# Reordered attention-aggregation pipeline (aggregation one group behind, deeper one-hot and gather buffering in reused SBUF) and earlier expert-input transposes

A Trainium2 kernel in raw Bass, reviewed for correctness before it was run.

## The reference

~~~python
import numpy as np
import jax
import jax.numpy as jnp
def _softmax(x, axis=-1):
    return jax.nn.softmax(x, axis=axis)
def _gelu(x):
    return jax.nn.gelu(x, approximate=True)
def _silu(x):
    return jax.nn.silu(x)
def _sigmoid(x):
    return jax.nn.sigmoid(x)
def _layernorm(x, axis=-1, eps=1e-05):
    m = jnp.mean(x, axis=axis, keepdims=True)
    v = jnp.var(x, axis=axis, keepdims=True)
    return (x - m) / jnp.sqrt(v + eps)
def _scatter_add(tgt, idx, src, axis=0):
    return tgt.at[idx].add(src)
def _segment_sum(src, seg, n):
    return jax.ops.segment_sum(src, seg, n)
kernel_name = 'mk_gnn_ffn_d1_gnn_r16_91088a'
def setup_inputs(seed: int=0):
    np.random.seed(seed)
    _w = jnp.asarray
    def _rec_inputs():
        import jax
        import jax.numpy as jnp
        _gk = jax.random.key(seed)
        x = -0.0002117 + 1 * jax.random.normal(jax.random.fold_in(_gk, 1), (6250, 256), jnp.float32)
        src = jax.random.randint(jax.random.fold_in(_gk, 2), (100000,), 0, 6250, jnp.int32)
        dst = jnp.minimum((6250 * jax.random.uniform(jax.random.fold_in(_gk, 3), (100000,)) ** 2.0).astype(jnp.int32), 99999)
        _o = jnp.argsort(dst, stable=True)
        src = src[_o]
        dst = dst[_o]
        return (x, src, dst)
    x, src, dst = _rec_inputs()
    def _L0_gnn_setup():
        import jax, jax.numpy as jnp
        import numpy as np
        N = 6250
        E = 100000
        H, F_IN, F_OUT = (8, 256, 32)
        key = jax.random.key(seed)
        k1, k2, k3, k4, k5 = jax.random.split(key, 5)
        x = jax.random.normal(k1, (N, F_IN), dtype=jnp.float32)
        edge_index = jax.random.randint(k2, (2, E), 0, N, dtype=jnp.int64)
        W = jax.random.normal(k3, (H, F_IN, F_OUT), dtype=jnp.float32) * (1.0 / np.sqrt(F_IN))
        a_src = jax.random.normal(k4, (H, F_OUT, 1), dtype=jnp.float32) * 0.1
        a_dst = jax.random.normal(k5, (H, F_OUT, 1), dtype=jnp.float32) * 0.1
        return {'x': x, 'edge_index': edge_index, 'W': W, 'a_src': a_src, 'a_dst': a_dst}
    _L0_gnn_all = _L0_gnn_setup()
    _L0_gnn_in = {k: v for k, v in _L0_gnn_all.items() if k in ('W', 'a_src', 'a_dst')}
    del _L0_gnn_all
    def _L0_ffn_setup():
        import jax, jax.numpy as jnp
        import numpy as np
        B, S, H, F, E, K = (8, 256, 256, 512, 16, 2)
        EPS = 1e-05
        key = jax.random.key(seed)
        ks = jax.random.split(key, 9)
        sc = 0.02
        return {'x': jax.random.normal(ks[0], (B, S, H), dtype=jnp.float32), 'gate_w': jax.random.normal(ks[1], (H, E), dtype=jnp.float32) * sc, 'gate_b': jnp.zeros((E,), dtype=jnp.float32), 'w1': jax.random.normal(ks[2], (E, H, F), dtype=jnp.float32) * sc, 'b1': jnp.zeros((E, F), dtype=jnp.float32), 'w2': jax.random.normal(ks[3], (E, F, H), dtype=jnp.float32) * sc, 'b2': jnp.zeros((E, H), dtype=jnp.float32), 'gamma': jnp.ones((H,), dtype=jnp.float32), 'beta': jnp.zeros((H,), dtype=jnp.float32)}
    _L0_ffn_all = _L0_ffn_setup()
    _L0_ffn_in = {k: v for k, v in _L0_ffn_all.items() if k in ('gate_w', 'gate_b', 'w1', 'b1', 'w2', 'b2', 'gamma', 'beta')}
    del _L0_ffn_all
    return {'x': x, 'src': src, 'dst': dst, 'L0_gnn_W': _L0_gnn_in['W'], 'L0_gnn_a_src': _L0_gnn_in['a_src'], 'L0_gnn_a_dst': _L0_gnn_in['a_dst'], 'L0_ffn_gate_w': _L0_ffn_in['gate_w'], 'L0_ffn_gate_b': _L0_ffn_in['gate_b'], 'L0_ffn_w1': _L0_ffn_in['w1'], 'L0_ffn_b1': _L0_ffn_in['b1'], 'L0_ffn_w2': _L0_ffn_in['w2'], 'L0_ffn_b2': _L0_ffn_in['b2'], 'L0_ffn_gamma': _L0_ffn_in['gamma'], 'L0_ffn_beta': _L0_ffn_in['beta']}
def reference(x, src, dst, L0_gnn_W, L0_gnn_a_src, L0_gnn_a_dst, L0_ffn_gate_w, L0_ffn_gate_b, L0_ffn_w1, L0_ffn_b1, L0_ffn_w2, L0_ffn_b2, L0_ffn_gamma, L0_ffn_beta):
    import jax
    import jax.numpy as jnp
    def _L0_gnn_ref(x, edge_index, W, a_src, a_dst):
        import jax, jax.numpy as jnp
        import numpy as np
        N = 6250
        E = 100000
        H, F_IN, F_OUT = (8, 256, 32)
        src, dst = (edge_index[0], edge_index[1])
        h = jnp.einsum('ni,hio->hno', x, W)
        attn_src = jnp.einsum('hno,ho->hn', h, a_src[..., 0])
        attn_dst = jnp.einsum('hno,ho->hn', h, a_dst[..., 0])
        edge_attn = jax.nn.leaky_relu(attn_src[:, src] + attn_dst[:, dst], negative_slope=0.2)
        edge_attn_exp = jnp.exp(edge_attn - jnp.max(edge_attn))
        attn_sum = jax.ops.segment_sum(edge_attn_exp.T, dst, num_segments=N)
        attn_norm = edge_attn_exp / (attn_sum[dst].T + 1e-10)
        weighted_h = attn_norm[..., None] * h[:, src]
        out = jax.ops.segment_sum(weighted_h.transpose(1, 0, 2), dst, num_segments=N)
        out = out.reshape(N, H * F_OUT)
        return out + x
    def _L0_ffn_ref(x, gate_w, gate_b, w1, b1, w2, b2, gamma, beta):
        import jax, jax.numpy as jnp
        import numpy as np
        B, S, H, F, E, K = (8, 256, 256, 512, 16, 2)
        EPS = 1e-05
        gate_logits = x @ gate_w + gate_b
        topk_vals, topk_idx = jax.lax.top_k(gate_logits, K)
        topk_w = jax.nn.softmax(topk_vals, axis=-1)
        h = jax.nn.relu(jnp.einsum('bsh,ehf->bsef', x, w1) + b1)
        expert_out = jnp.einsum('bsef,efh->bseh', h, w2) + b2
        sel = jnp.take_along_axis(expert_out, topk_idx[:, :, :, None], axis=2)
        moe = jnp.sum(topk_w[..., None] * sel, axis=2)
        y = x + moe
        mu = jnp.mean(y, axis=-1, keepdims=True)
        var = jnp.var(y, axis=-1, keepdims=True)
        return (y - mu) / jnp.sqrt(var + EPS) * gamma + beta
    edge_index = jnp.stack([src, dst])
    x = x + _L0_gnn_ref(_layernorm(x, axis=-1), edge_index, L0_gnn_W, L0_gnn_a_src, L0_gnn_a_dst)
    x = x + _L0_ffn_ref(_layernorm(x, axis=-1)[None], L0_ffn_gate_w, L0_ffn_gate_b, L0_ffn_w1, L0_ffn_b1, L0_ffn_w2, L0_ffn_b2, L0_ffn_gamma, L0_ffn_beta)[0]
    return x
_drawn_inputs = setup_inputs
def setup_inputs(seed=0):
    import zlib
    import numpy as np
    out = dict(_drawn_inputs(seed))
    spreads = {'L0_ffn_gate_b': (0.0, 0.348),
     'L0_ffn_b1': (0.0, 0.8),
     'L0_ffn_b2': (0.0, 0.328),
     'L0_ffn_gamma': (1.0, 0.2),
     'L0_ffn_beta': (0.0, 0.1)}
    factors = {'L0_ffn_w1': 2.763}
    for name, (base, spread) in spreads.items():
        noise = np.random.default_rng([zlib.crc32(name.encode()), seed]).standard_normal(out[name].shape)
        drawn = base * np.exp(spread * noise) if base else spread * noise
        out[name] = jnp.asarray(drawn.astype(out[name].dtype))
    for name, factor in factors.items():
        out[name] = (out[name] * factor).astype(out[name].dtype)
    return out
~~~

## The kernel before

This version passed the check below.

Parts that the change does not touch are left out, as marked.

~~~python
from contextlib import ExitStack
import concourse.bass as bass
from concourse import mybir
from concourse.alu_op_type import AluOpType as ALU
ACT = mybir.ActivationFunctionType
AXIS_FREE = mybir.AxisListType.X
F32 = mybir.dt.float32
I32 = mybir.dt.int32
U32 = mybir.dt.uint32
P = 128
NODES = 6250
EDGES = 100000
HEADS, F_IN, F_OUT = 8, 256, 32
EXPERTS, HIDDEN, TOP_K = 16, 512, 2
LN_EPS = 1e-5
SUM_EPS = 1e-10
SLOPE = 0.2
FAR_BELOW = -1e30
EXP_TOP = 80.0
TILES = -(-NODES // P)
LAST_ROWS = NODES - (TILES - 1) * P
CHUNKS = -(-EDGES // P)
GROUP = 8
GROUPS = -(-(CHUNKS + TILES - 1) // GROUP)
STEPS = GROUPS * GROUP
STEP_BLOCKS = -(-STEPS // P)
ROW = F_IN + HEADS
AD = HEADS + 1
BATCH = 7
BATCHES = TILES // BATCH
SLOT_TILES = (NODES * TOP_K + EXPERTS * (P - 1)) // P
BLOCKS = EXPERTS * TILES
NO_ROW = 1 << 20
KC = F_IN // P
FC = HIDDEN // P
assert TILES % BATCH == 0 and SLOT_TILES <= P and ROW <= 512
class Marks:
    def __init__(self):
# ... lines 39 to 42 left out
class Queue:
    def __init__(self, marks, sem):
        self.marks, self.sem, self.count, self.items = marks, sem, 0, []
    def do(self, emit, name=None):
        if name is not None:
            self.count += 1
            self.marks.put(name, self.sem, self.count)
        self.items.append(("do", emit, self.sem if name is not None else None))
    def dma(self, emit, counter, name):
        counter[1] += 16
        if name is not None:
            self.marks.put(name, counter[0], counter[1])
        self.items.append(("dma", emit, counter[0]))
    def wait(self, *names):
        for name in names:
            self.items.append(("wait", name, None))
    def emit(self, eng):
        passed = {}
# ... lines 61 to 70 left out
def build_program(nc, x, src, dst, w_gnn, a_src, a_dst, gate_w, gate_b, w1, b1, w2, b2, gamma, beta, out):
    ctx = ExitStack()
    with ctx:
        ctx.enter_context(nc.allow_non_contiguous_dma(reason="one dst per chunk, few and small"))
        def sb(name, shape, dt=F32):
            return ctx.enter_context(nc.sbuf_tensor(name, shape, dt))
        def dram(name, shape, dt=F32):
            return nc.dram_tensor(name, shape, dt, kind="Internal").ap()
        def sem(name):
            return ctx.enter_context(nc.semaphore(name))
        def counter(name):
            return [sem(name), 0]
        node_rows = dram("node_rows", [TILES * P, ROW])
        x_plus_xn = dram("x_plus_xn", [TILES * P, F_IN])
        x1_beta = dram("x1_beta", [TILES * P, F_IN])
# ... lines 86 to 90 left out
        region0 = sb("region0", [P, EXPERTS * KC * HIDDEN])
        region1 = sb("region1", [P, EXPERTS * FC * F_IN])
        region2 = sb("region2", [P, 7 * 1024 + 512])
        region3 = sb("region3", [P, 2 * STEPS + 24 * P])
        x_all = region0[:, 0:TILES * F_IN].rearrange("p (t f) -> p t f", f=F_IN)
        w1_sb = region0[:, :]
        w2_sb = region1[:, :]
        acc = region1[:, 0:TILES * ROW]
        acc_t = acc.rearrange("p (t c) -> p t c", c=ROW)
        over_chunks = region1[:, 0:10 * CHUNKS].rearrange("p (n c) -> p n c", c=CHUNKS)
        first_bc, delta_bc, iota_chunk, junk = [over_chunks[:, n, :] for n in range(4)]
        row_a, row_b, row_c, row_d = [over_chunks[0:1, n, :] for n in range(4, 8)]
        ends_i = over_chunks[0:1, 8:10, :].bitcast(I32)
        blank = region1[0:BLOCKS // BATCH, 10 * CHUNKS:10 * CHUNKS + BATCH * P].bitcast(I32)
        behind = TILES * ROW
        def next_behind(parts, width):
            nonlocal behind
            behind += width
            return region1[0:parts, behind - width:behind]
        rows_i = next_behind(P, 4 * P).rearrange("p (s m) -> p s m", m=P).bitcast(I32)
        rows_f = next_behind(P, 4 * P).rearrange("p (s m) -> p s m", m=P)
        w_cat = next_behind(P, KC * (ROW + HEADS)).rearrange("p (c m) -> p c m", c=KC)
        a_bc = next_behind(P, 2 * F_IN).rearrange("p (n f) -> p n f", n=2)
        b1_rows = next_behind(EXPERTS, HIDDEN)
        pad_i = next_behind(1, 2 * P).bitcast(I32)
        assert behind <= EXPERTS * FC * F_IN
        dloc = region3[:, 0:STEPS]
        src_idx = region3[:, STEPS:2 * STEPS].bitcast(U32)
        oh_base = 2 * STEPS
        onehot = region3[:, oh_base:oh_base + 16 * P].rearrange("p (s m) -> p s m", m=P)
        onehot_t = region3[:, oh_base + 16 * P:oh_base + 24 * P].rearrange("p (s m) -> p s m", m=P)
        b2_bc = region3[:, 0:EXPERTS * F_IN]
        cut = [0, TILES * EXPERTS, TILES * 8, TILES * 8, (TILES + 1) * EXPERTS]
        logits, top_v, top_i, base = [
            region3[:, sum(cut[:n + 1]):sum(cut[:n + 2])].rearrange("p (t e) -> p t e", e=e)
            for n, e in enumerate((EXPERTS, 8, 8, EXPERTS))]
        top_i = top_i.bitcast(U32)
        iota_row_i = sb("iota_row_i", [P, P], I32)
        iota_row = sb("iota_row", [P, P])
        iota_col_i = sb("iota_col_i", [P, 1], I32)
        iota_col = sb("iota_col", [P, 1])
        ident = sb("ident", [P, P])
        before = sb("before", [P, P])
        ones = sb("ones", [P, P])
        kcol_i = sb("kcol_i", [P, STEP_BLOCKS], I32)
        kcol = sb("kcol", [P, STEP_BLOCKS])
        step_c = sb("step_c", [P, STEP_BLOCKS])
        step_ci = sb("step_ci", [P, STEP_BLOCKS], U32)
        step_d = sb("step_d", [P, STEP_BLOCKS])
        step_t = sb("step_t", [P, STEP_BLOCKS])
        step_t128 = sb("step_t128", [P, STEP_BLOCKS])
        step_tc = sb("step_tc", [P, STEP_BLOCKS])
        tile_row = sb("tile_row", [1, STEP_BLOCKS * P], I32)
        tfirst = sb("tfirst", [1, GROUPS])
        tile_base = sb("tile_base", [P, TILES, AD])
        stats = sb("stats", [P, BATCH, 6])
# ... lines 147 to 150 left out
        shift = sb("shift", [P, TILES])
        neg_max = sb("neg_max", [P, GROUPS + 1])
        run_max = sb("run_max", [1, GROUPS + 1])
        fall = sb("fall", [P, GROUPS])
        z = sb("z", [P, 2, GROUP, HEADS])
        cap = sb("cap", [P, 2, GROUP])
        zmax = sb("zmax", [P, 2])
        gmax = sb("gmax", [1, 2])
        late = sb("late", [P, GROUPS])
        late_min = sb("late_min", [P, 1])
        eps_row = sb("eps_row", [1, P])
        eps_bc = sb("eps_bc", [P, TILES])
        rsum = sb("rsum", [P, TILES, HEADS])
        gate_sb = sb("gate_sb", [P, KC, EXPERTS])
        gate_b_sb = sb("gate_b_sb", [1, EXPERTS])
# ... lines 166 to 188 left out
        token_u = sb("token_u", [P, P], U32)
        b1_col = sb("b1_col", [P, FC, EXPERTS])
        gamma_bc = sb("gamma_bc", [P, F_IN])
        beta_bc = sb("beta_bc", [P, F_IN])
        bank = [ctx.enter_context(nc.psum_tensor(f"bank{i}", [P, 512], F32)) for i in range(8)]
        marks = Marks()
        V = Queue(marks, sem("vector_done"))
        S = Queue(marks, sem("scalar_done"))
        T = Queue(marks, sem("tensor_done"))
        G = Queue(marks, sem("pool_done"))
        D = Queue(marks, sem("sync_done"))
        def copy_s(out_, in_):
            return lambda e: e.activation(out_, in_, ACT.Copy)
        ld = {n: counter(f"ld_{n}") for n in ("dstcopy", "srccopy", "ends", "wg", "gate", "b1")}
        D.dma(lambda e: e.dma_start(dst_pad[0:EDGES].rearrange("(a b) -> a b", a=16),
                                    dst.rearrange("(a b) -> a b", a=16)), ld["dstcopy"], None)
# ... lines 205 to 212 left out
        for c in range(KC):
            D.dma(lambda e, c=c: e.dma_start(w_cat[:, c, 0:F_IN].rearrange("p (h o) -> p h o", o=F_OUT),
                                             w_gnn[:, c * P:(c + 1) * P, :].rearrange("h p o -> p h o")),
                  ld["wg"], None)
# ... lines 217 to 307 left out
        for b in range(STEP_BLOCKS):
            V.do(lambda e, b=b: e.scalar_tensor_tensor(junk, iota_chunk, step_c[:, b:b + 1], delta_bc,
                                                       ALU.is_equal, ALU.mult,
                                                       accum_out=step_d[:, b:b + 1]), ("delta", b))
            V.wait(("delta", b))
        V.do(lambda e: e.tensor_tensor(step_t[:, :], step_d[:, :], kcol[:, :], ALU.add), "step_t")
        V.wait("step_t")
# ... lines 315 to 317 left out
        for n, col in enumerate((step_tc, step_t)):
            for b in range(STEP_BLOCKS):
                T.do(lambda e, n=n, b=b, col=col: e.transpose(
                    bank[2 * n + b // 4][0:1, (b % 4) * P:(b % 4 + 1) * P], col[:, b:b + 1], ident[:, :]),
                    ("tile_tr", n, b))
        V.wait(("tile_tr", 0, STEP_BLOCKS - 1))
        V.do(lambda e: e.tensor_copy(tile_row[:, 0:512], bank[0][0:1, :]))
        V.do(lambda e: e.tensor_copy(tile_row[:, 512:STEP_BLOCKS * P], bank[1][0:1, 0:STEP_BLOCKS * P - 512]),
             "tile_row")
        V.wait(("tile_tr", 1, STEP_BLOCKS - 1))
        half = 512 // GROUP
        V.do(lambda e: e.tensor_copy(tfirst[:, 0:half], bank[2][0:1, 0:512:GROUP]))
# ... lines 330 to 332 left out
        for b in range(STEP_BLOCKS):
            if b == 0:
                G.wait("step_ci", "src_pad", "dst_pad")
            for n, table in enumerate((src_pad, dst_pad)):
# ... lines 337 to 339 left out
                G.dma(lambda e, b=b, slot=slot, table=table: e.indirect_dma_start(
                    rows_i[:, slot, :], None, table.rearrange("(c e) -> c e", e=P),
                    bass.IndirectOffsetOnAxis(step_ci[:, b:b + 1], 0)), rows_d[slot], ("rows", b, n))
        G.wait(("delta", STEP_BLOCKS - 1), "tfirst", ("chunk_bc", 1, 1), "table0")
        G.do(lambda e: e.memset(acc, 0.0), "acc0")
        for b in range(STEP_BLOCKS):
            for n in range(2):
                slot = 2 * (b % 2) + n
                V.wait(("rows", b, n))
                if b >= 2:
                    V.wait(("rows_tr", b - 2, n))
# ... lines 351 to 383 left out
        h_out = [counter(f"h_out{i}") for i in range(2)]
        s_out = [counter(f"s_out{i}") for i in range(4)]
        def rstd_of(tag, t0, n):
            V.wait((tag, "aggr", t0 + n - 1))
# ... lines 388 to 398 left out
        H_GROUP = 4
# ... lines 400 to 406 left out
        for t in range(TILES):
# ... lines 408 to 425 left out
            if t == 0:
                T.wait(("rows_sb", STEP_BLOCKS - 1, 1))
            if t >= 2:
                T.wait(("A_xt", t - 2))
            for c in range(KC):
                T.do(lambda e, t=t, c=c, s4=s4: e.transpose(
                    bank[t % 2][:, c * P:(c + 1) * P], xn_buf[:, s4, c * P:(c + 1) * P], ident[:, :]),
                    ("A_tr", t) if c == KC - 1 else None)
            S.wait(("A_tr", t))
# ... lines 435 to 437 left out
            def a_matmul(t):
# ... lines 439 to 442 left out
                for c in range(KC):
                    T.do(lambda e, t=t, c=c, s4=s4: e.matmul(
                        bank[2 + t % 2][:, 0:ROW + HEADS], xt_buf[:, s4, c * P:(c + 1) * P], w_cat[:, c, :],
                        start=(c == 0), stop=(c == KC - 1)), ("A_mm", t) if c == KC - 1 else None)
                s8 = t % 8
                S.wait(("A_mm", t))
                if t >= 8 and t % H_GROUP == 0:
                    S.wait(("h_out", t // H_GROUP - 2))
                S.do(copy_s(h_buf[:, s8, :], bank[2 + t % 2][:, 0:ROW]), ("A_h", t))
                S.do(copy_s(tile_base[:, t, 0:HEADS], bank[2 + t % 2][:, ROW:ROW + HEADS]), ("A_ad", t))
                if t % H_GROUP == H_GROUP - 1 or t == TILES - 1:
                    g = t // H_GROUP
                    n = t % H_GROUP + 1
                    D.wait(("A_h", t))
                    D.dma(lambda e, g=g, n=n: e.dma_start(
                        node_rows[g * H_GROUP * P:(g * H_GROUP + n) * P, :].rearrange("(t p) c -> p t c", p=P),
                        h_buf[:, (g % 2) * H_GROUP:(g % 2) * H_GROUP + n, :]), h_out[g % 2], ("h_out", g))
            if t >= 1:
                a_matmul(t - 1)
        a_matmul(TILES - 1)
        H_OUTS = (TILES - 1) // H_GROUP + 1
        T.wait("b1", ("A_h", TILES - 1), ("A_ad", TILES - 1))
        for f in range(FC):
            T.do(lambda e, f=f: e.transpose(bank[7][:, f * EXPERTS:(f + 1) * EXPERTS],
                                            b1_rows[:, f * P:(f + 1) * P], ident[0:EXPERTS, 0:EXPERTS]),
                 ("b1_tr", f))
        S.wait(("b1_tr", FC - 1))
        S.do(copy_s(b1_col[:, :, :].rearrange("p c e -> p (c e)"), bank[7][:, 0:FC * EXPERTS]), "b1_col")
        w1_ld = counter("ld_w1")
        D.wait(("A_xn", TILES - 1), ("A_s", TILES - 1))
        for e0 in range(0, EXPERTS, 4):
            for c in range(KC):
                D.dma(lambda e, e0=e0, c=c: e.dma_start(
                    w1_sb.rearrange("p (x c f) -> p x c f", c=KC, f=HIDDEN)[:, e0:e0 + 4, c, :],
                    w1[e0:e0 + 4, c * P:(c + 1) * P, :].rearrange("x p f -> p x f")), w1_ld,
                    "w1" if e0 + 4 == EXPERTS and c == KC - 1 else None)
        gathered = region2[:, 0:3 * GROUP * ROW].rearrange("p (s j c) -> p s j c", s=3, c=ROW)
        row_in = [counter(f"row_in{i}") for i in range(3)]
        for g in range(GROUPS):
            if g == 0:
                for i in (H_OUTS - 2, H_OUTS - 1):
                    G.wait(("h_out", i))
                G.wait(("rows_sb", STEP_BLOCKS - 1, 0))
                for t in range(TILES - 4, TILES):
                    G.wait(("s_out", t))
                G.wait(("A_mm", TILES - 1))
            if g >= 3:
                G.wait(("agg", g - 3, GROUP - 1))
            for j in range(GROUP):
                k = g * GROUP + j
                G.dma(lambda e, g=g, j=j, k=k: e.indirect_dma_start(
                    gathered[:, g % 3, j, :], None, node_rows,
                    bass.IndirectOffsetOnAxis(src_idx[:, k:k + 1], 0)), row_in[g % 3],
                    ("row_in", g) if j == GROUP - 1 else None)
        TR_BANKS, Z_BANKS, M_BANK, AGG_BANKS = (0, 1), (2, 3), 4, (5, 6, 7)
        def b_onehot(g):
            if g == 0:
                V.wait(("rows_sb", STEP_BLOCKS - 1, 1))
            if g >= 2:
                V.wait(("agg", g - 2, GROUP - 1))
            for j in range(GROUP):
                k = g * GROUP + j
                V.do(lambda e, g=g, j=j, k=k: e.tensor_scalar(
                    onehot[:, (g % 2) * GROUP + j, :], iota_row[:, :], dloc[:, k:k + 1], None, ALU.is_equal),
                    ("onehot", g, j) if j % 4 == 3 else None)
        def b_transposes(g):
            for half in range(2):
                T.wait(("onehot", g, half * 4 + 3))
                if g >= 1:
                    T.wait(("oh_t", g - 1, half))
                for j in range(half * 4, half * 4 + 4):
                    T.do(lambda e, g=g, j=j, half=half: e.transpose(
                        bank[TR_BANKS[half]][:, (j % 4) * P:(j % 4 + 1) * P],
                        onehot[:, (g % 2) * GROUP + j, :], ident[:, :]),
                        ("oh_tr", g, half) if j % 4 == 3 else None)
                S.wait(("oh_tr", g, half))
                if g >= 1:
                    S.wait(("ad_mm", g - 1))
                S.do(copy_s(onehot_t[:, half * 4:half * 4 + 4, :].rearrange("p s m -> p (s m)"),
                            bank[TR_BANKS[half]][:, :]), ("oh_t", g, half))
        def b_attn_dst(g):
            T.wait(("oh_t", g, 1))
            if g == 0:
                T.wait("tile_row", "inits", ("A_ad", TILES - 1))
            if g >= 2:
                T.wait(("z_add", g - 2), ("cap", g - 2))
            def emit(e, g=g):
                _, tiles = nc.values_load_multi_w_load_instructions(
                    tile_row[0:1, g * GROUP:(g + 1) * GROUP], engines=[mybir.EngineType.PE], min_val=0,
                    max_val=TILES - 1, skip_runtime_bounds_check_because="the value was clamped on chip")
                flat = tile_base[:, :, :].rearrange("p t c -> p (t c)")
                for j in range(GROUP):
                    ins = e.matmul(bank[Z_BANKS[g % 2]][:, j * AD:(j + 1) * AD], onehot_t[:, j, :],
                                   flat[:, bass.ds(tiles[j] * AD, AD)], start=True, stop=True)
                return ins
            T.do(emit, ("ad_mm", g))
            S.wait(("ad_mm", g))
            if g >= 2:
                S.wait(("z_cap", g - 2))
            S.do(lambda e, g=g: e.activation(
                cap[:, g % 2, :],
                bank[Z_BANKS[g % 2]][:, 0:GROUP * AD].rearrange("p (j c) -> p j c", c=AD)[:, :, HEADS],
                ACT.Copy, bias=FAR_BELOW, scale=-2.0 * FAR_BELOW), ("cap", g))
        def b_logits(g):
            zg = z[:, g % 2, :, :]
            V.wait(("row_in", g), ("cap", g))
            if g >= 2:
                V.wait(("p", g - 2))
            V.do(lambda e: e.tensor_tensor(
                zg, bank[Z_BANKS[g % 2]][:, 0:GROUP * AD].rearrange("p (j c) -> p j c", c=AD)[:, :, 0:HEADS],
                gathered[:, g % 3, :, F_IN:ROW], ALU.add), ("z_add", g))
            V.wait(("z_add", g))
            V.do(lambda e: e.scalar_tensor_tensor(zg, zg, SLOPE, zg, ALU.mult, ALU.max), ("z_relu", g))
            V.wait(("z_relu", g), ("cap", g))
            V.do(lambda e: e.tensor_tensor(zg, zg, cap[:, g % 2, :].unsqueeze(2).broadcast_to(
                [P, GROUP, HEADS]), ALU.min), ("z_cap", g))
            V.wait(("z_cap", g))
            if g >= 2:
                V.wait(("max_tr", g - 2))
            V.do(lambda e: e.tensor_reduce(zmax[:, g % 2:g % 2 + 1], zg.rearrange("p j h -> p (j h)"),
                                           AXIS_FREE, ALU.max), ("zmax", g))
        def b_max_tr(g):
            T.wait(("zmax", g))
            if g >= 1:
                T.wait(("gmax", g - 1))
            T.do(lambda e: e.transpose(bank[M_BANK][0:1, 0:P], zmax[:, g % 2:g % 2 + 1], ident[:, :]),
                 ("max_tr", g))
        def b_max(g):
            V.wait(("max_tr", g))
            V.do(lambda e: e.tensor_reduce(gmax[:, g % 2:g % 2 + 1], bank[M_BANK][0:1, 0:P], AXIS_FREE,
                                           ALU.max), ("gmax", g))
            V.wait(("gmax", g))
            V.do(lambda e: e.tensor_tensor(run_max[:, g + 1:g + 2], run_max[:, g:g + 1],
                                           gmax[:, g % 2:g % 2 + 1], ALU.max), ("run_max", g))
        def b_max_bc(g):
            T.wait(("run_max", g))
            if g >= 1:
                T.wait(("neg_max", g - 1))
            T.do(lambda e: e.matmul(bank[M_BANK][:, P + 8:P + 9], ones[0:1, :], run_max[:, g + 1:g + 2],
                                    start=True, stop=True), ("max_bc", g))
        def b_exp(g):
            S.wait(("max_bc", g))
            S.do(lambda e: e.activation(neg_max[:, g + 1:g + 2], bank[M_BANK][:, P + 8:P + 9], ACT.Copy,
                                        scale=-1.0), ("neg_max", g))
            S.wait(("neg_max", g), ("z_cap", g))
            S.do(lambda e: e.activation(gathered[:, g % 3, :, F_IN:ROW], z[:, g % 2, :, :], ACT.Exp,
                                        bias=neg_max[:, g + 1:g + 2]), ("p", g))
            S.do(lambda e: e.activation(fall[:, g:g + 1], neg_max[:, g:g + 1], ACT.Exp, scale=-1.0,
                                        bias=neg_max[:, g + 1:g + 2]), ("fall", g))
        def b_weigh(g):
            V.wait(("p", g))
            for half in range(2):
                js = slice(half * 4, half * 4 + 4)
                hv = gathered[:, g % 3, js, 0:F_IN].rearrange("p j (h o) -> p j h o", o=F_OUT)
                pv = gathered[:, g % 3, js, F_IN:ROW].unsqueeze(3).broadcast_to([P, 4, HEADS, F_OUT])
                V.do(lambda e, hv=hv, pv=pv: e.tensor_tensor(hv, hv, pv, ALU.mult), ("weigh", g, half))
        def b_aggregate(g):
            for j in range(GROUP):
                k = g * GROUP + j
                T.wait(("weigh", g, j // 4))
                if k >= 3:
                    T.wait(("add", (k - 3) // GROUP, (k - 3) % GROUP))
                T.do(lambda e, g=g, j=j, k=k: e.matmul(
                    bank[AGG_BANKS[k % 3]][:, 0:ROW], onehot[:, (g % 2) * GROUP + j, :],
                    gathered[:, g % 3, j, :], start=True, stop=True), ("agg", g, j))
        def b_add(g):
            V.wait(("fall", g))
            if g == 0:
                V.wait("acc0", "tile_row", "t_done")
            regs = {}
            def load(e, g=g):
                _, regs[g] = nc.values_load_multi_w_load_instructions(
                    tile_row[0:1, g * GROUP:(g + 1) * GROUP], engines=[mybir.EngineType.DVE], min_val=0,
                    max_val=TILES - 1, skip_runtime_bounds_check_because="the value was clamped on chip")
            V.do(load)
            for j in range(GROUP):
                k = g * GROUP + j
                V.wait(("agg", g, j))
                if k >= 1:
                    V.wait(("add", (k - 1) // GROUP, (k - 1) % GROUP))
                def emit(e, g=g, j=j, k=k):
                    rows = acc[:, bass.ds(regs[g][j] * ROW, ROW)]
                    new = bank[AGG_BANKS[k % 3]][:, 0:ROW]
                    if j == 0:
                        return e.scalar_tensor_tensor(rows, rows, fall[:, g:g + 1], new, ALU.mult, ALU.add)
                    return e.tensor_tensor(rows, rows, new, ALU.add)
                V.do(emit, ("add", g, j))
        V.wait(("delta", STEP_BLOCKS - 1))
        V.do(lambda e: e.memset(zmax[:, :], FAR_BELOW), "t_done")
        b_onehot(0)
        b_transposes(0)
        b_attn_dst(0)
        for g in range(GROUPS):
            b_logits(g)
            b_max_tr(g)
            if g >= 1:
                b_add(g - 1)
            b_max(g)
            b_max_bc(g)
            b_exp(g)
            if g + 1 < GROUPS:
                b_onehot(g + 1)
                b_transposes(g + 1)
                b_attn_dst(g + 1)
            b_weigh(g)
            b_aggregate(g)
        b_add(GROUPS - 1)
        LAST = ("add", GROUPS - 1, GROUP - 1)
        T.wait("tfirst", LAST)
        T.do(lambda e: e.matmul(bank[0][:, 0:GROUPS], ones[0:1, :], tfirst[:, :], start=True, stop=True),
             "tfirst_bc")
        V.wait("tfirst_bc", ("neg_max", GROUPS - 1))
        V.do(lambda e: e.tensor_scalar(late[:, :], bank[0][:, 0:GROUPS], iota_col[:, :], -FAR_BELOW,
                                       ALU.is_gt, ALU.mult), "late")
        V.wait("late")
        V.do(lambda e: e.tensor_tensor(late[:, :], late[:, :], neg_max[:, 1:GROUPS + 1], ALU.add), "late2")
        V.wait("late2")
        V.do(lambda e: e.tensor_reduce(late_min[:, :], late[:, :], AXIS_FREE, ALU.min), "late_min")
        V.wait("late_min")
        V.do(lambda e: e.tensor_scalar(late_min[:, :], late_min[:, :], neg_max[:, GROUPS:GROUPS + 1], EXP_TOP,
                                       ALU.subtract, ALU.min), "late3")
        S.wait("late3")
        S.do(lambda e: e.activation(late_min[:, :], late_min[:, :], ACT.Exp), "late4")
        T.wait("late4", "late")
        T.do(lambda e: e.transpose(bank[0][0:1, 0:P], late_min[:, :], ident[:, :]), "eps_tr")
        V.wait("eps_tr")
        V.do(lambda e: e.tensor_scalar(eps_row[:, :], bank[0][0:1, 0:P], SUM_EPS, None, ALU.mult), "eps_row")
        T.wait("eps_row")
        T.do(lambda e: e.matmul(bank[1][:, 0:TILES], ones[0:1, :], eps_row[:, 0:TILES], start=True, stop=True),
             "eps_bc")
        V.wait("eps_bc")
        V.do(lambda e: e.tensor_copy(eps_bc[:, :], bank[1][:, 0:TILES]), "eps")
        V.wait("eps", LAST)
        V.do(lambda e: e.tensor_tensor(rsum[:, :, :], acc_t[:, :, F_IN:ROW],
                                       eps_bc[:, :].unsqueeze(2).broadcast_to([P, TILES, HEADS]), ALU.add),
             "sums")
        V.wait("sums")
        V.do(lambda e: e.reciprocal(rsum[:, :, :], rsum[:, :, :]), "rsum")
        V.do(lambda e: e.tensor_scalar(base[:, 0, :], iota_row[:, 0:EXPERTS], float(TILES * P), None, ALU.mult),
             "base0")
        s_all = region2[:, 0:2 * BATCH * F_IN].rearrange("p (s t f) -> p s t f", s=2, f=F_IN)
        y_all = region2[:, 2 * BATCH * F_IN:4 * BATCH * F_IN].rearrange("p (s t f) -> p s t f", s=2, f=F_IN)
        yt_buf = region2[:, 4 * BATCH * F_IN:4 * BATCH * F_IN + 2 * F_IN].rearrange("p (s f) -> p s f", f=F_IN)
        s_in = [counter(f"s_in{i}") for i in range(2)]
        y_out = [counter(f"y_out{i}") for i in range(2)]
        x1_out = [counter(f"x1_out{i}") for i in range(2)]
        table_dma = counter("table_dma")
        w2_ld = counter("ld_w2")
        w2_at = 0
        def rows_of(table, q):
            return table[q * BATCH * P:(q + 1) * BATCH * P, :].rearrange("(t p) f -> p t f", p=P)
        def c_load(q):
            if q == 0:
                D.wait(("agg", GROUPS - 1, GROUP - 1))
            if q >= 2:
                D.wait(("x1_out", q - 2))
            D.dma(lambda e: e.dma_start(s_all[:, q % 2, :, :], rows_of(x_plus_xn, q)), s_in[q % 2], ("s_in", q))
        def c_residual(q):
            for t in range(q * BATCH, (q + 1) * BATCH):
                hv = acc_t[:, t, 0:F_IN].rearrange("p (h o) -> p h o", o=F_OUT)
                if t == 0:
                    V.wait("rsum")
                V.do(lambda e, t=t, hv=hv: e.tensor_tensor(
                    hv, hv, rsum[:, t, :].unsqueeze(2).broadcast_to([P, HEADS, F_OUT]), ALU.mult), ("C_gat", t))
                G.wait(("C_gat", t), ("s_in", q))
                G.do(lambda e, t=t, q=q: e.tensor_tensor(acc_t[:, t, 0:F_IN], acc_t[:, t, 0:F_IN],
                                                         s_all[:, q % 2, t % BATCH, :], ALU.add), ("C_x1", t))
        def c_norm(q):
# ... lines 711 to 718 left out
            for t in range(t0, t0 + BATCH):
# ... lines 720 to 735 left out
                for c in range(KC):
                    T.do(lambda e, t=t, c=c: e.transpose(
                        bank[4 + t % 2][:, c * P:(c + 1) * P],
                        y_all[:, q % 2, t % BATCH, c * P:(c + 1) * P], ident[:, :]),
                        ("C_ytr", t) if c == KC - 1 else None)
                S.wait(("C_ytr", t))
# ... lines 742 to 902 left out
        XG = 4
# ... lines 904 to 925 left out
        def d_scatter(j):
            G.wait(("D_y", j))
            G.dma(lambda e: e.indirect_dma_start(
                choice_rows, bass.IndirectOffsetOnAxis(dest_u[:, j:j + 1], 0), y_buf[:, j % 3, :], None,
                bounds_check=NODES * TOP_K - 1, oob_is_err=False), yb_out[j % 3], ("yb_out", j))
        X_BANKS, HID_BANKS, HIDT_BANKS, Y_BANKS = (0, 1), (2, 3), (4, 5), (6, 7)
        def d_xtr(j):
            T.wait(("xg", j))
            if j == 0:
# ... lines 935 to 937 left out
            for c in range(KC):
                T.do(lambda e, c=c: e.transpose(bank[X_BANKS[j % 2]][:, c * P:(c + 1) * P],
                                                xg_buf[:, j % XG, c * P:(c + 1) * P], ident[:, :]),
                     ("D_xtr", j) if c == KC - 1 else None)
            S.wait(("D_xtr", j))
# ... lines 943 to 945 left out
        def expert_of(e, j, kind):
            _, (v,) = nc.values_load_multi_w_load_instructions(
                expert_row[0:1, j:j + 1], engines=[kind], min_val=0, max_val=EXPERTS - 1,
                skip_runtime_bounds_check_because="the value was clamped on chip")
            return v
        def d_layer1(j):
# ... lines 952 to 956 left out
            def emit(e):
                x_ = expert_of(e, j, mybir.EngineType.PE)
                for c in range(KC):
                    ins = e.matmul(bank[HID_BANKS[j % 2]][:, :], xgt_buf[:, j % 2, c * P:(c + 1) * P],
                                   flat_w1[:, bass.ds(x_ * (KC * HIDDEN) + c * HIDDEN, HIDDEN)],
                                   start=(c == 0), stop=(c == KC - 1))
                return ins
# ... lines 964 to 968 left out
        def d_hidden(j):
# ... lines 970 to 972 left out
            for f in range(FC):
                T.do(lambda e, f=f: e.transpose(bank[HIDT_BANKS[j % 2]][:, f * P:(f + 1) * P],
                                                hid_buf[:, j % 2, f * P:(f + 1) * P], ident[:, :]),
                     ("D_htr", j) if f == FC - 1 else None)
            S.wait(("D_htr", j))
            if j == 0:
                S.wait("expert_row", "b1_col")
            if j >= 2:
                S.wait(("D_l2", j - 2))
            def emit(e):
                x_ = expert_of(e, j, mybir.EngineType.Activation)
                flat_b1 = b1_col[:, :, :].rearrange("p c e -> p (c e)")
                for f in range(FC):
                    ins = e.activation(hidt_buf[:, j % 2, f * P:(f + 1) * P],
                                       bank[HIDT_BANKS[j % 2]][:, f * P:(f + 1) * P], ACT.Relu,
                                       bias=flat_b1[:, bass.ds(x_ + f * EXPERTS, 1)])
                return ins
            S.do(emit, ("D_ht", j))
        def d_layer2(j):
# ... lines 992 to 996 left out
            def emit(e):
                x_ = expert_of(e, j, mybir.EngineType.PE)
                for f in range(FC):
                    ins = e.matmul(bank[Y_BANKS[j % 2]][:, 0:F_IN], hidt_buf[:, j % 2, f * P:(f + 1) * P],
                                   flat_w2[:, bass.ds(x_ * (FC * F_IN) + f * F_IN, F_IN)],
                                   start=(f == 0), stop=(f == FC - 1))
                return ins
            T.do(emit, ("D_l2", j))
            V.wait(("D_l2", j))
            if j == 0:
                V.wait("b2", "expert_row")
            if j >= 3:
                V.wait(("yb_out", j - 3))
            def emit_y(e):
                x_ = expert_of(e, j, mybir.EngineType.DVE)
                return e.tensor_tensor(y_buf[:, j % 3, :], bank[Y_BANKS[j % 2]][:, 0:F_IN],
                                       b2_bc[:, bass.ds(x_ * F_IN, F_IN)], ALU.add)
            V.do(emit_y, ("D_y", j))
        for j in range(XG - 1):
            d_gather(j)
        d_xtr(0)
        for i in range(SLOT_TILES + 2):
            if i < SLOT_TILES:
                d_layer1(i)
            if 1 <= i <= SLOT_TILES:
                d_hidden(i - 1)
            if i + 1 < SLOT_TILES:
                d_xtr(i + 1)
            if i >= 2:
                d_layer2(i - 2)
            if i + XG - 1 < SLOT_TILES:
                d_gather(i + XG - 1)
            if i >= 2:
                d_scatter(i - 2)
        n_e = BATCH * F_IN
        e_slot = [region0[:, s * 4 * n_e:(s + 1) * 4 * n_e] for s in range(2)]
        e_y0 = [v[:, 0:n_e].rearrange("p (t f) -> p t f", f=F_IN) for v in e_slot]
        e_x1 = [v[:, n_e:2 * n_e].rearrange("p (t f) -> p t f", f=F_IN) for v in e_slot]
        e_ch = [v[:, 2 * n_e:4 * n_e].rearrange("p (t k f) -> p t k f", k=TOP_K, f=F_IN) for v in e_slot]
        e_in = [counter(f"e_in{i}") for i in range(2)]
        e_chin = [counter(f"e_chin{i}") for i in range(2)]
        out_d = [counter(f"out{i}") for i in range(2)]
        for q in range(BATCHES):
            s = q % 2
            full = BATCH if q < BATCHES - 1 else BATCH - 1
            t0 = q * BATCH
            if q == 0:
                D.wait(("D_l1", SLOT_TILES - 1))
            if q >= 2:
                D.wait(("out", q - 2), ("E_g", t0 - BATCH - 1))
            D.dma(lambda e, q=q, s=s: e.dma_start(e_y0[s], rows_of(y0_rows, q)), e_in[s], None)
            D.dma(lambda e, q=q, s=s: e.dma_start(e_x1[s], rows_of(x1_beta, q)), e_in[s], ("e_in", q))
            if q == 0:
                for j in range(SLOT_TILES - 3, SLOT_TILES):
                    D.wait(("yb_out", j))
            D.dma(lambda e, q=q, s=s, full=full, t0=t0: e.dma_start(
# ... lines 1053 to 1116 left out
_INS = ["x", "src", "dst", "L0_gnn_W", "L0_gnn_a_src", "L0_gnn_a_dst", "L0_ffn_gate_w", "L0_ffn_gate_b",
        "L0_ffn_w1", "L0_ffn_b1", "L0_ffn_w2", "L0_ffn_b2", "L0_ffn_gamma", "L0_ffn_beta"]
def kernel(**inputs):
# ... lines 1120 to 1125 left out
    for name in _INS:
        a = _np.ascontiguousarray(inputs[name])
        arrays[f"in_{name}"] = a
        args.append(nc.dram_tensor(f"in_{name}", a.shape, _mybir.dt.from_np(a.dtype), kind="ExternalInput").ap())
    args.append(nc.dram_tensor("out", (NODES, F_IN), _mybir.dt.float32, kind="ExternalOutput").ap())
# ... lines 1131 to 1134 left out
~~~

## The change

The edge loop is software-pipelined. Group g−1's aggregation matmuls and accumulator adds now run in slices inside group g's logits, running maximum and exponent, so TensorE, VectorE and ScalarE wait less on each other. To allow this, `onehot` grows to three group slots and the gathered rows to four. `onehot_t` and the fourth gather slot move into the part of `region1` behind the accumulator, whose earlier contents are dead by then. In the expert phase the input transposes run two tiles ahead instead of one.

~~~diff
--- before.py
+++ after.py
@@ -116,10 +116,10 @@
         assert behind <= EXPERTS * FC * F_IN
         dloc = region3[:, 0:STEPS]
         src_idx = region3[:, STEPS:2 * STEPS].bitcast(U32)
         oh_base = 2 * STEPS
-        onehot = region3[:, oh_base:oh_base + 16 * P].rearrange("p (s m) -> p s m", m=P)
-        onehot_t = region3[:, oh_base + 16 * P:oh_base + 24 * P].rearrange("p (s m) -> p s m", m=P)
+        onehot = region3[:, oh_base:oh_base + 24 * P].rearrange("p (s m) -> p s m", m=P)
+        onehot_t = region1[:, TILES * ROW:TILES * ROW + 8 * P].rearrange("p (s m) -> p s m", m=P)
         b2_bc = region3[:, 0:EXPERTS * F_IN]
         cut = [0, TILES * EXPERTS, TILES * 8, TILES * 8, (TILES + 1) * EXPERTS]
         logits, top_v, top_i, base = [
             region3[:, sum(cut[:n + 1]):sum(cut[:n + 2])].rearrange("p (t e) -> p t e", e=e)
@@ -475,36 +475,42 @@
                 D.dma(lambda e, e0=e0, c=c: e.dma_start(
                     w1_sb.rearrange("p (x c f) -> p x c f", c=KC, f=HIDDEN)[:, e0:e0 + 4, c, :],
                     w1[e0:e0 + 4, c * P:(c + 1) * P, :].rearrange("x p f -> p x f")), w1_ld,
                     "w1" if e0 + 4 == EXPERTS and c == KC - 1 else None)
-        gathered = region2[:, 0:3 * GROUP * ROW].rearrange("p (s j c) -> p s j c", s=3, c=ROW)
-        row_in = [counter(f"row_in{i}") for i in range(3)]
+        slot_at = [region2[:, i * GROUP * ROW:(i + 1) * GROUP * ROW] for i in range(3)]
+        fourth = TILES * ROW + 8 * P
+        slot_at.append(region1[:, fourth:fourth + GROUP * ROW])
+        gathered = [v.rearrange("p (j c) -> p j c", c=ROW) for v in slot_at]
+        SLOTS = len(gathered)
+        row_in = [counter(f"row_in{i}") for i in range(SLOTS)]
         for g in range(GROUPS):
             if g == 0:
                 for i in (H_OUTS - 2, H_OUTS - 1):
                     G.wait(("h_out", i))
                 G.wait(("rows_sb", STEP_BLOCKS - 1, 0))
                 for t in range(TILES - 4, TILES):
                     G.wait(("s_out", t))
                 G.wait(("A_mm", TILES - 1))
-            if g >= 3:
-                G.wait(("agg", g - 3, GROUP - 1))
+            if g == SLOTS - 1:
+                G.wait("b1_col")
+            if g >= SLOTS:
+                G.wait(("agg", g - SLOTS, GROUP - 1))
             for j in range(GROUP):
                 k = g * GROUP + j
                 G.dma(lambda e, g=g, j=j, k=k: e.indirect_dma_start(
-                    gathered[:, g % 3, j, :], None, node_rows,
-                    bass.IndirectOffsetOnAxis(src_idx[:, k:k + 1], 0)), row_in[g % 3],
+                    gathered[g % SLOTS][:, j, :], None, node_rows,
+                    bass.IndirectOffsetOnAxis(src_idx[:, k:k + 1], 0)), row_in[g % SLOTS],
                     ("row_in", g) if j == GROUP - 1 else None)
         TR_BANKS, Z_BANKS, M_BANK, AGG_BANKS = (0, 1), (2, 3), 4, (5, 6, 7)
         def b_onehot(g):
             if g == 0:
                 V.wait(("rows_sb", STEP_BLOCKS - 1, 1))
-            if g >= 2:
-                V.wait(("agg", g - 2, GROUP - 1))
+            if g >= 3:
+                V.wait(("agg", g - 3, GROUP - 1))
             for j in range(GROUP):
                 k = g * GROUP + j
                 V.do(lambda e, g=g, j=j, k=k: e.tensor_scalar(
-                    onehot[:, (g % 2) * GROUP + j, :], iota_row[:, :], dloc[:, k:k + 1], None, ALU.is_equal),
+                    onehot[:, (g % 3) * GROUP + j, :], iota_row[:, :], dloc[:, k:k + 1], None, ALU.is_equal),
                     ("onehot", g, j) if j % 4 == 3 else None)
         def b_transposes(g):
             for half in range(2):
                 T.wait(("onehot", g, half * 4 + 3))
@@ -512,9 +518,9 @@
                     T.wait(("oh_t", g - 1, half))
                 for j in range(half * 4, half * 4 + 4):
                     T.do(lambda e, g=g, j=j, half=half: e.transpose(
                         bank[TR_BANKS[half]][:, (j % 4) * P:(j % 4 + 1) * P],
-                        onehot[:, (g % 2) * GROUP + j, :], ident[:, :]),
+                        onehot[:, (g % 3) * GROUP + j, :], ident[:, :]),
                         ("oh_tr", g, half) if j % 4 == 3 else None)
                 S.wait(("oh_tr", g, half))
                 if g >= 1:
                     S.wait(("ad_mm", g - 1))
@@ -549,9 +555,9 @@
             if g >= 2:
                 V.wait(("p", g - 2))
             V.do(lambda e: e.tensor_tensor(
                 zg, bank[Z_BANKS[g % 2]][:, 0:GROUP * AD].rearrange("p (j c) -> p j c", c=AD)[:, :, 0:HEADS],
-                gathered[:, g % 3, :, F_IN:ROW], ALU.add), ("z_add", g))
+                gathered[g % SLOTS][:, :, F_IN:ROW], ALU.add), ("z_add", g))
             V.wait(("z_add", g))
             V.do(lambda e: e.scalar_tensor_tensor(zg, zg, SLOPE, zg, ALU.mult, ALU.max), ("z_relu", g))
             V.wait(("z_relu", g), ("cap", g))
             V.do(lambda e: e.tensor_tensor(zg, zg, cap[:, g % 2, :].unsqueeze(2).broadcast_to(
@@ -584,70 +590,79 @@
             S.wait(("max_bc", g))
             S.do(lambda e: e.activation(neg_max[:, g + 1:g + 2], bank[M_BANK][:, P + 8:P + 9], ACT.Copy,
                                         scale=-1.0), ("neg_max", g))
             S.wait(("neg_max", g), ("z_cap", g))
-            S.do(lambda e: e.activation(gathered[:, g % 3, :, F_IN:ROW], z[:, g % 2, :, :], ACT.Exp,
+            S.do(lambda e: e.activation(gathered[g % SLOTS][:, :, F_IN:ROW], z[:, g % 2, :, :], ACT.Exp,
                                         bias=neg_max[:, g + 1:g + 2]), ("p", g))
             S.do(lambda e: e.activation(fall[:, g:g + 1], neg_max[:, g:g + 1], ACT.Exp, scale=-1.0,
                                         bias=neg_max[:, g + 1:g + 2]), ("fall", g))
         def b_weigh(g):
             V.wait(("p", g))
             for half in range(2):
                 js = slice(half * 4, half * 4 + 4)
-                hv = gathered[:, g % 3, js, 0:F_IN].rearrange("p j (h o) -> p j h o", o=F_OUT)
-                pv = gathered[:, g % 3, js, F_IN:ROW].unsqueeze(3).broadcast_to([P, 4, HEADS, F_OUT])
+                hv = gathered[g % SLOTS][:, js, 0:F_IN].rearrange("p j (h o) -> p j h o", o=F_OUT)
+                pv = gathered[g % SLOTS][:, js, F_IN:ROW].unsqueeze(3).broadcast_to([P, 4, HEADS, F_OUT])
                 V.do(lambda e, hv=hv, pv=pv: e.tensor_tensor(hv, hv, pv, ALU.mult), ("weigh", g, half))
-        def b_aggregate(g):
-            for j in range(GROUP):
+        def b_aggregate(g, js):
+            for j in js:
                 k = g * GROUP + j
                 T.wait(("weigh", g, j // 4))
                 if k >= 3:
                     T.wait(("add", (k - 3) // GROUP, (k - 3) % GROUP))
                 T.do(lambda e, g=g, j=j, k=k: e.matmul(
-                    bank[AGG_BANKS[k % 3]][:, 0:ROW], onehot[:, (g % 2) * GROUP + j, :],
-                    gathered[:, g % 3, j, :], start=True, stop=True), ("agg", g, j))
-        def b_add(g):
-            V.wait(("fall", g))
-            if g == 0:
-                V.wait("acc0", "tile_row", "t_done")
-            regs = {}
+                    bank[AGG_BANKS[k % 3]][:, 0:ROW], onehot[:, (g % 3) * GROUP + j, :],
+                    gathered[g % SLOTS][:, j, :], start=True, stop=True), ("agg", g, j))
+        add_tiles = {}
+        def b_add(g, js):
             def load(e, g=g):
-                _, regs[g] = nc.values_load_multi_w_load_instructions(
+                _, add_tiles[g] = nc.values_load_multi_w_load_instructions(
                     tile_row[0:1, g * GROUP:(g + 1) * GROUP], engines=[mybir.EngineType.DVE], min_val=0,
                     max_val=TILES - 1, skip_runtime_bounds_check_because="the value was clamped on chip")
-            V.do(load)
-            for j in range(GROUP):
+            if js[0] == 0:
+                V.wait(("fall", g))
+                if g == 0:
+                    V.wait("acc0", "tile_row")
+                V.do(load)
+            for j in js:
                 k = g * GROUP + j
                 V.wait(("agg", g, j))
                 if k >= 1:
                     V.wait(("add", (k - 1) // GROUP, (k - 1) % GROUP))
                 def emit(e, g=g, j=j, k=k):
-                    rows = acc[:, bass.ds(regs[g][j] * ROW, ROW)]
+                    rows = acc[:, bass.ds(add_tiles[g][j] * ROW, ROW)]
                     new = bank[AGG_BANKS[k % 3]][:, 0:ROW]
                     if j == 0:
                         return e.scalar_tensor_tensor(rows, rows, fall[:, g:g + 1], new, ALU.mult, ALU.add)
                     return e.tensor_tensor(rows, rows, new, ALU.add)
                 V.do(emit, ("add", g, j))
-        V.wait(("delta", STEP_BLOCKS - 1))
-        V.do(lambda e: e.memset(zmax[:, :], FAR_BELOW), "t_done")
         b_onehot(0)
         b_transposes(0)
         b_attn_dst(0)
-        for g in range(GROUPS):
-            b_logits(g)
-            b_max_tr(g)
-            if g >= 1:
-                b_add(g - 1)
-            b_max(g)
-            b_max_bc(g)
-            b_exp(g)
+        for g in range(GROUPS + 1):
+            if g < GROUPS:
+                b_logits(g)
             if g + 1 < GROUPS:
                 b_onehot(g + 1)
+            if g >= 1:
+                b_aggregate(g - 1, range(0, 3))
+            if g < GROUPS:
+                b_max_tr(g)
+            if g + 1 < GROUPS:
                 b_transposes(g + 1)
+            if g >= 1:
+                b_add(g - 1, range(0, 3))
+                b_aggregate(g - 1, range(3, 5))
+            if g < GROUPS:
+                b_max(g)
+                b_max_bc(g)
+                b_exp(g)
+            if g >= 1:
+                b_aggregate(g - 1, range(5, GROUP))
+                b_add(g - 1, range(3, GROUP))
+            if g + 1 < GROUPS:
                 b_attn_dst(g + 1)
-            b_weigh(g)
-            b_aggregate(g)
-        b_add(GROUPS - 1)
+            if g < GROUPS:
+                b_weigh(g)
         LAST = ("add", GROUPS - 1, GROUP - 1)
         T.wait("tfirst", LAST)
         T.do(lambda e: e.matmul(bank[0][:, 0:GROUPS], ones[0:1, :], tfirst[:, :], start=True, stop=True),
              "tfirst_bc")
@@ -1014,15 +1029,16 @@
             V.do(emit_y, ("D_y", j))
         for j in range(XG - 1):
             d_gather(j)
         d_xtr(0)
+        d_xtr(1)
         for i in range(SLOT_TILES + 2):
             if i < SLOT_TILES:
                 d_layer1(i)
             if 1 <= i <= SLOT_TILES:
                 d_hidden(i - 1)
-            if i + 1 < SLOT_TILES:
-                d_xtr(i + 1)
+            if i + 2 < SLOT_TILES:
+                d_xtr(i + 2)
             if i >= 2:
                 d_layer2(i - 2)
             if i + XG - 1 < SLOT_TILES:
                 d_gather(i + XG - 1)
~~~

## The check

The check is the build for the chip, then a run in the instruction-level simulator with its race detector on. The run must end, and the outputs must be finite and agree with the reference within bounds. The ways it can end:

A. it passes
B. a data race: two accesses to the same memory (SBUF, PSUM or DRAM) that nothing orders, a PSUM bank conflict among them
C. a semaphore race: a wait that different increments can meet, or an increment or clear that is not ordered with a wait and can change what the wait sees
D. deadlock or hang: instructions wait on each other for ever, whether the build finds the cycle, the simulator stops, or the run times out
E. NaN or inf turns up in an output or on the way
F. wrong values: finite, but they differ from the reference by more than the check allows
G. a read of memory that was never written or still holds another tile's data, or an access out of bounds
H. the build refuses the kernel: no space, an operand or instruction that the hardware rules do not allow, or a check of the builder such as low-precision accumulation
I. the chip stops the program with an error

## The review, before the run

**Sizes.** `acc` ends at 49·264 = 12936. `onehot_t` takes 12936..13960, exactly the old `rows_i` and `rows_f`. The fourth gather slot takes 13960..16072, under 16384, and covers `w_cat`, `a_bc`, `b1_rows` and `pad_i`. `onehot` takes 1664..4736, the end of `region3`. Everything fits.

**`onehot_t` over `rows_i`/`rows_f`.** ScalarE first writes it after `("oh_tr", 0, 0)`. That follows `("onehot", 0, 3)`, which follows `V.wait(("rows_sb", STEP_BLOCKS - 1, 1))`. The row transposes precede the one-hot transposes in TensorE's queue. Reuse is guarded by `S.wait(("ad_mm", g - 1))`. Safe.

**Fourth slot.** Group 3 is its first writer. The gather queue has already waited for `src_pad`, `dst_pad` and `("A_mm", TILES - 1)`, and now waits for `"b1_col"`, so `pad_i`, `w_cat` and `b1_rows` are finished. `a_bc` feeds `w_cat`, which precedes `A_mm`. None of these waits needs a later gather. In phase C, `c_load(0)` waits for `("agg", GROUPS - 1, GROUP - 1)`, and the other engines are behind `LAST`, so w2 loads cannot land early.

**Gather counters.** Each group adds 8·16 = 128 to `row_in[g % 4]`. Group g+4 is issued only after `("agg", g, 7)`, which needs `row_in(g)` to be complete. No wait can be met by another group's increments.

**One-hot slots.** At trip g, VectorE writes slot (g+1)%3, last used by group g−2. It waits for `("agg", g - 2, 7)`, issued in trip g−1; that group's transposes are earlier on TensorE.

**Deadlock.** Order in trip g:
- VectorE: logits(g), onehot(g+1), add(g−1, 0..2), max(g), add(g−1, 3..7), weigh(g).
- TensorE: agg(g−1, 0..2), max_tr(g), oh_tr(g+1), agg 3..4, max_bc(g), agg 5..7, ad_mm(g+1).
- ScalarE: oh_t(g+1), neg_max/p/fall(g), cap(g+1).

agg 0..2 need add(g−2, 5..7) from the previous trip. agg 3 and 4 need adds 0 and 1, both ahead of max(g). agg 5, 6 and 7 need adds 2, 3 and 4, which need only aggs 2, 3 and 4. No cycle. Trip 104 drains group 103 completely.

**PSUM.** The Trainium skill's PSUM page says collisions go by bank and quadrant, so different columns of one bank still need order. Bank 4 is the delicate one: `max_tr(g)` does not name `neg_max(g-1)`. But zmax(g) follows weigh(g−1), which waits for p(g−1), which follows neg_max(g−1). The order still holds because `b_weigh` stays last in the trip. Banks 0/1 wait for `oh_t`, banks 2/3 for `z_add` and `cap`, and banks 5–7 for `add` of k−3. Bank 7's earlier b1 use is closed through p(0).

**Registers and values.** `add_tiles[g]` is loaded once, when `js[0] == 0`, and no other VectorE register load comes between the slices. `fall` is applied only at j = 0. Each add waits for its predecessor, so the accumulation order is unchanged. Dropping the `zmax` memset is harmless: `tensor_reduce` fills all 128 partitions of the column before its transpose. Nothing visible still names `t_done`.

**Expert phase.** `d_xtr(i + 2)` reuses bank and `xgt_buf` parity i%2 after `d_layer1(i)` in TensorE order. Its gather was issued in trip i−1 or in the initial three. Tiles 0..112 are each covered once.

**Least trust.** `d_xtr(1)` now precedes the waits of `d_layer1(0)`. Bank 1's last routing reader must therefore be covered by the `j == 0` wait in `d_xtr` or by the gather, and those lines are not shown. Second is the register-offset write to `acc` beside live buffers in the same tensor; the offsets are clamped to 0..48, so real addresses stay below 12936.

Chances: A 80%, B 9%, C 1%, D 2%, E 1%, F 2%, G 2%, H 2%, I 1%.

Forecast: A

## The result

The version passed the check.

## Why

The change holds because `onehot` was deepened in step with the new lag, the slices are queued so that no engine waits on work behind itself, and the tail of `region1` is dead before each new tenant writes it.

**`onehot`, three slots.** Trip g builds group g+1 before group g−1 is aggregated, so groups g−1, g and g+1 are live together. `onehot[:, (g % 3) * GROUP + j, :]` gives each its own slot. `V.wait(("agg", g - 3, GROUP - 1))`, called with g+1, waits for group g−2, whose matmuls were queued in trip g−1. With two slots and the old wait, VectorE would stop in `b_onehot(g + 1)` for `("agg", g - 1, 7)`. That matmul needs `("add", g - 1, 4)`, which stands later in VectorE's own queue, so the kernel would hang (not run). Two slots with the new wait would overwrite one-hots not yet aggregated (not run).

**Order of the slices.** Matmul k waits for add k−3.
- TensorE in trip g runs agg 0..2 of group g−1, `max_tr(g)`, the transposes, agg 3..4, `max_bc(g)`, then agg 5..7.
- VectorE runs add 0..2, `b_max(g)`, then add 3..7.
- Agg 3 and 4 need adds 0 and 1, and agg 5 needs add 2, all queued ahead of `b_max(g)`. Agg 6 and 7 need adds 3 and 4, whose own matmuls come earlier on TensorE, as does the `max_tr(g)` that `b_max(g)`, ahead of those adds, waits for.

If the first slice took seven matmuls, agg 6 would stand before `max_tr(g)` on TensorE, while add 3 stands after `b_max(g)` on VectorE. TensorE would wait for add 3, and VectorE would wait in `b_max(g)` for `max_tr(g)`: a deadlock (not run).

**Fourth gather slot.** It spans 13960..16072 of `region1`, over `w_cat`, `a_bc`, `b1_rows` and `pad_i`. `G.wait(("A_mm", TILES - 1))` covers the `w_cat` reads. `b1_rows`, at 15016..15528, is read later, by the transposes feeding `b1_col`. Group 3 has no earlier group to wait for, so `G.wait("b1_col")` is the explicit order between those reads and its gather. Without that line nothing visible orders the two, and `b1_rows` could be overwritten first (not run).

**`onehot_t`.** It replaces `rows_i` and `rows_f` at 12936..13960. ScalarE's first write follows `("oh_tr", 0, 0)`, which follows `("onehot", 0, 3)`, which VectorE queues after `V.wait(("rows_sb", STEP_BLOCKS - 1, 1))`. The memset of `acc` stops at 12936.

**Gather counters.** A group adds 8·16 = 128 to its counter. Group g+4 is issued only after `("agg", g, 7)`. That matmul needs `weigh`, which VectorE queues after its wait for `("row_in", g)`.

**Bank 4.** `b_max_tr(g)` does not name `("neg_max", g - 1)`. One order comes through VectorE: `zmax(g)` is queued after `b_weigh(g - 1)`, which waits for `("p", g - 1)`, which ScalarE issues after `neg_max(g - 1)`. It is not the sole path: `zmax(g)` also follows VectorE's wait for `("cap", g)`, which ScalarE issues after `neg_max(g - 1)`, and the aggregation slice 0..2 ahead of `max_tr(g)` on TensorE waits for `("weigh", g - 1, 0)`.

**End of the loop.** 104 groups run in 105 trips, and the last trip only aggregates and adds group 103. Group 103 sits in slot 103 % 4 = 3, the one in `region1`. `D.wait(("agg", GROUPS - 1, GROUP - 1))` in `c_load(0)` therefore covers its last read.

**Numbers.** Each add still waits for the one before it, and `fall` is applied only at j = 0, so the accumulation order is unchanged. Removing the `zmax` memset is harmless, since `tensor_reduce` writes the whole column before its transpose.

**Not settled.** The waits of `d_xtr` under `if j == 0:`, those of `d_layer1` and the issue of the w2 loads are left out above. The pass shows that no fault was found there, not which line orders them. No speed is shown.

## On a chip

The Trainium skill's PSUM page says that two engines on one bank and quadrant at once raise an error and spoil data; the traced waits keep such pairs apart in the edge loop, but no chip run is shown. The pass also leaves open whether the new interleaving is faster, since no timing is shown.

## The review in hindsight

The forecast of A was right. The deciding step was counting the k−3 dependence against both queues: "agg 5, 6 and 7 need adds 2, 3 and 4, which need only aggs 2, 3 and 4." Adds 3 and 4 also stand behind `b_max(g)`, but its `max_tr(g)` precedes agg 3 on TensorE, as the review's list shows. That closes the likeliest fault of this reordering, a cycle between TensorE and VectorE. The bank 4 paragraph was also useful, because it found an unnamed order through `b_weigh` instead of accepting that the waits looked complete. That order is not the sole support, though: the wait for `("cap", g)` and the aggregation slice ahead of `max_tr(g)` give it too.

There is one more small gap. The review checked that `onehot` ends at the end of `region3` but did not follow that region's later users. `base` spans 1568..2368, over part of one-hot slot 0, and `base0` is written by VectorE after `V.wait("eps", LAST)`. `LAST` needs the final matmul, so the order holds. The `b2_bc` load, at 0..4096, is not shown.

Its claim that "w2 loads cannot land early" rests partly on lines left out, because the issue of those loads is not shown. The doubt it named about `d_xtr(1)` was fairly placed. The pass reports no fault there but does not show which wait covers it.

## What to carry to other kernels

When a consumer is moved one trip later, recount how many groups are live at the point where the producer writes, and change the slot count and the distance of the reuse wait together. Then write out each engine's queue for one trip and check that every wait is met by something that does not stand behind the waiter, directly or through another engine's queue. When a buffer moves into memory thought dead, find the last reader of every earlier tenant; the first use of a ring slot has no older group to wait for, so look for another order, or a wait of its own, after those readers. Look too for orders that no wait names, such as a PSUM bank kept safe by where other calls stand in a queue.
